# A change to a kernel

A Trainium2 kernel in raw Bass. Each change is traced through the code before it is run; then its result is given, and at the end why.

## The inputs

From the reference program:

~~~python
kernel_name = 'mk_seq_preln_d2_jaxref_r4_bf4af1'
~~~

The reference program's inputs, by name, type and shape:

~~~text
L0_attn_x: float32 [8, 512, 256]
L0_attn_W_in: float32 [256, 1024]
L0_attn_conv_k: float32 [4, 256, 512]
L0_attn_conv_b: float32 [512]
L0_attn_W_x: float32 [512, 96]
L0_attn_W_dt: float32 [64, 512]
L0_attn_b_dt: float32 [512]
L0_attn_A_log: float32 [512, 16]
L0_attn_D: float32 [512]
L0_attn_W_out: float32 [512, 256]
L0_ffn_ln1_w: float32 [256]
L0_ffn_ln1_b: float32 [256]
L0_ffn_ln2_w: float32 [256]
L0_ffn_ln2_b: float32 [256]
L0_ffn_conv_w: float32 [256, 1, 3]
L0_ffn_attn_w: float32 [256, 768]
L0_ffn_proj_w: float32 [256, 256]
L0_ffn_router_w: float32 [256, 4]
L0_ffn_expert_wv: float32 [4, 256, 2048]
L0_ffn_expert_proj: float32 [4, 1024, 256]
L1_attn_W_in: float32 [256, 1024]
L1_attn_conv_w: float32 [512, 1, 4]
L1_attn_ln_gamma: float32 [512]
L1_attn_ln_beta: float32 [512]
L1_attn_W_xproj: float32 [512, 33]
L1_attn_A_param: float32 [512, 16]
L1_attn_D: float32 [512]
L1_attn_W_out: float32 [512, 256]
L1_ffn_Wg: float32 [16, 256]
L1_ffn_bias_corr: float32 [16]
L1_ffn_W1: float32 [16, 128, 256]
L1_ffn_W2: float32 [16, 256, 128]
L1_ffn_Ws1: float32 [256, 256]
L1_ffn_Ws2: float32 [256, 256]
~~~

## The kernel

This version passes the check below. Parts that the changes do not touch are left out, as marked.

~~~python
from contextlib import ExitStack
import numpy as np
import concourse.bass as bass
from concourse import mybir
from concourse.alu_op_type import AluOpType as ALU
F32 = mybir.dt.float32
BF16 = mybir.dt.bfloat16
I32 = mybir.dt.int32
ACT = mybir.ActivationFunctionType
AX = mybir.AxisListType
NB = 8
T = 512
# ... lines 13 to 21 left out
    def take(self, shape, dt=F32, parts=128):
        n = int(np.prod(shape))
        w = n if dt == F32 else (n + 1) // 2
        a = self.t[0:parts, self.at:self.at + w]
        self.at += w
        assert self.at <= self.end, (self.at, self.end)
        if dt != F32:
            a = a.bitcast(dt)
        if len(shape) == 2:
            a = a.rearrange("p (a b) -> p a b", b=shape[1])
        elif len(shape) == 3:
            a = a.rearrange("p (a b c) -> p a b c", b=shape[1], c=shape[2])
        return a
# ... lines 35 to 42 left out
class Turns:
    def __init__(self, bufs, sems, before=None):
        self.bufs, self.sems, self.n = bufs, sems, len(bufs)
        self.before = before or [0] * len(bufs)
    def buf(self, use):
        return self.bufs[use % self.n]
    def over(self, use):
        return self.sems[use % self.n], 1
    def done(self, use):
        return self.sems[use % self.n], use // self.n + 1 + self.before[use % self.n]
class Landings:
    def __init__(self, sems, before):
        self.sems, self.n, self.before = sems, len(sems), before
    def over(self, use):
        return self.sems[use % self.n], 16
    def done(self, use):
        return self.sems[use % self.n], 16 * (use // self.n + 1) + self.before[use % self.n]
# ... lines 60 to 118 left out
    def ring(self, bufs, uses, at=0):
        n = len(bufs)
        before = self.free_n[at:at + n]
# ... lines 122 to 125 left out
        before = self.land_n[at:at + n]
# ... lines 127 to 156 left out
class StageA:
    def __init__(self, m):
        self.m = m
        ar = Arena(m.Z, m.LO, m.HI)
# ... lines 161 to 169 left out
        self.rest = ar.take([3, 512])
# ... lines 171 to 186 left out
        self.turned = m.banks[4:6]
# ... lines 188 to 197 left out
        self.uses = first
# ... lines 199 to 214 left out
    def bank(self, *step):
        ring = self.rings[self.RINGS[step[0]]]
        r = self.uses[self.RINGS[step[0]]][step]
        if step[0] in ("conv", "step") and step[1] == 0:
            c = step[2]
            return self.turned[c % 2], ring.over(r), ring.done(r - 2) if c > 1 else None
        if step[:2] == ("lift", 0):
            c = step[2]
            return self.m.banks[7 - c % 2], ring.over(r), ring.done(r - 2) if c > 1 else ring.done(self.uses[1]["flip", 0, 1])
        return ring.buf(r), ring.over(r), ring.done(r - 1) if r else None
    def made(self, *step):
        n = self.RINGS[step[0]]
        return self.s[f"made{n}"], self.uses[n][step] + 1
    def over(self, *step):
        n = self.RINGS[step[0]]
        return self.rings[n].done(self.uses[n][step])
# ... lines 231 to 294 left out
    def walk(self, **do):
        for what, *at in self.steps:
            if what in do:
                do[what](*at)
    def sp(self, e):
# ... lines 300 to 326 left out
        def recall(b):
            e.wait_ge(*self.summed(16 * b + 14))
            if b + 2 < NB:
                e.wait_ge(*self.made("flip", b + 2, 1))
            e.wait_ge(*self.made("step", b + 1, 3))
            e.wait_ge(*self.made("side", b + 1))
            e.wait_ge(s["d_scr"], 16 * (b + 2))
            e.dma_start(self.rest, self.sum(16 * b + 14)).then_inc(s["d_recall"], 16)
        self.walk(spill=spill, fill=fill, recall=recall)
    def pe(self, e):
# ... lines 337 to 347 left out
        def tap(w):
            e.wait_ge(s["win_t"], 3)
            e.wait_ge(s["d_conv"], 64)
            if w == 3:
                e.wait_ge(*self.over("flip", 0, 1))
# ... lines 353 to 359 left out
        def bank(*step):
            o, over, before = self.bank(*step)
            if before:
                e.wait_ge(*before)
            return o
        def flip(b, kb):
# ... lines 366 to 376 left out
        def conv(b, c, i):
            w, k = divmod(i, 2)
            if i == 0:
# ... lines 380 to 383 left out
                for kb in range(2):
                    e.wait_ge(*self.over("flip", b, kb))
# ... lines 386 to 431 left out
        def back(b, c):
# ... lines 433 to 440 left out
        def proj(b, j, q):
            i, k = divmod(q, 4)
            t = 2 * j + i
            if q == 0:
                bank("proj", b, j)
                for c in range(4):
                    e.wait_ge(*self.over("back", b, c))
# ... lines 448 to 467 left out
        self.walk(win=win, tap=tap, flip=flip, lift=lift, conv=conv, mix=mix, mixc=mixc, side=side, step=step, turn=turn, back=back, proj=proj,
                  last_back=last_back, last_proj=last_proj)
    def act(self, e):
# ... lines 471 to 485 left out
        def evac(out, *step, func=ACT.Copy, **kw):
            o, over, before = self.bank(*step)
            e.wait_ge(*self.made(*step))
            e.activation(out, o[0:out.shape[0], :], func, **kw).then_inc(*over)
        def rstd(b):
            e.wait_ge(s["moments"], b + 1)
            act_rstd(e, m, own, self.sb).then_inc(s["rstd"], 1)
        def norm(b):
            s6, mv, r = self.sb
            e.wait_ge(s["nb"], b + 1)
            if b:
                e.wait_ge(*self.made("flip", b - 1, 1))
            if b >= 3:
                e.wait_ge(*self.made("back", b - 3, 3))
# ... lines 500 to 503 left out
        def flipped(b, kb):
            if b:
                e.wait_ge(*self.made("conv", b - 1, 3))
                e.wait_ge(*self.made("lift", b - 1, 3))
            evac(self.n_fm[:, kb, 3:515], "flip", b, kb)
        def lifted(b, c):
            if b >= 2:
                e.wait_ge(*self.made("proj", b - 2, 1))
# ... lines 512 to 530 left out
        def mixed(b):
            if b:
                e.wait_ge(s["d_scr"], 16 * b)
                e.wait_ge(*self.made("step", b - 1, 3))
                e.wait_ge(*self.made("side", b - 1))
            if b >= 2:
                e.wait_ge(*self.made("back", b - 2, 3))
# ... lines 538 to 570 left out
        self.walk(won=won, tapped=tapped, rstd=rstd, norm=norm, flipped=flipped, lifted=lifted, conved=conved, silu=silu, siluc=siluc, mixed=mixed, softh=softh,
                  stepped=stepped, soft=soft, drive=drive, turn=turn)
    def dve(self, e):
# ... lines 574 to 589 left out
        def stats(b):
# ... lines 591 to 595 left out
            dve_stats(e, own, lambda i: m.X[:, 4 * b + i, :], self.sb).then_inc(s["moments"], 1)
        def minus(b):
            s6, mv, r = self.sb
            e.wait_ge(s["rstd"], b + 1)
            e.scalar_tensor_tensor(self.nb, mv[:, :, 0], -1.0, r, ALU.mult, ALU.mult).then_inc(s["nb"], 1)
        def sided(b):
            o, over, before = self.bank("side", b)
            e.wait_ge(*self.made("side", b))
# ... lines 604 to 648 left out
        def first_turn(k):
# ... lines 650 to 652 left out
            if n == 0:
                e.wait_ge(*self.over("side", b))
                if b >= 2:
                    e.wait_ge(*self.made("back", b - 2, 3))
# ... lines 657 to 660 left out
        def gate(b, c):
            y, over, before = self.bank("back", b, c)
            z = self.zs[b % 2][:, c, :]
            e.wait_ge(*self.made("back", b, c))
# ... lines 665 to 669 left out
        def back_to_x(b, j):
            o, over, before = self.bank("proj", b, j)
            e.wait_ge(*self.made("proj", b, j))
# ... lines 673 to 686 left out
        self.walk(won=won, tapped=tapped, stats=stats, minus=minus, sided=sided, clip=clip, cliph=cliph, duh=duh, recur=recur, turn=turn, gate=gate,
                  back_to_x=back_to_x, join=join, last_gate=last_gate, last_x=last_x)
    def pool(self, e):
# ... lines 690 to 720 left out
        def odd(b):
            e.wait_ge(*self.summed(16 * b + 15))
            e.wait_ge(s["d_recall"], 16 * (b + 1))
            e.dma_start(self.rest, self.sum(16 * b + 15), accum_op=ALU.add).then_inc(s["d_rest_odd"], 16)
        self.walk(du=du, fill=fill, add=add, odd=odd)
class Route:
# ... lines 727 to 729 left out
    def __init__(self, m, ar, stage):
# ... lines 731 to 744 left out
        self.s = {n: m.lasting("r_" + n) for n in (
            "d_r", "d_fill", "moments", "rstd", "nb", "nt", "prod", "ob", "posi", "d_rows")}
# ... lines 747 to 752 left out
    def pe_steps(self, e):
        m, s, ring, uses, prod = self.m, self.s, self.b.ring, self.b.uses, self.s["prod"]
        def bank(*step):
            r = uses[step]
            e.wait_ge(*ring.done(r - 2))
            return ring.buf(r)
        def route(b, p):
            if p == 4:
                e.wait_ge(s["nt"], b + 1)
                for kb in range(2):
                    o = bank("route", b, 4, kb)
                    for i in range(4):
                        ins = e.transpose(o[:, i * 128:(i + 1) * 128], self.nt[b][i][:, kb * 128:(kb + 1) * 128], m.ident)
                    ins.then_inc(prod, 1)
            elif p == 6:
                for kb in range(2):
                    e.wait_ge(*ring.done(uses["route", b, 4, kb]))
                e.wait_ge(s["d_r"], 48)
                o = bank("route", b, 6)
# ... lines 772 to 775 left out
                ins.then_inc(prod, 1)
            elif p == 8:
                o = bank("route", b, 8)
# ... lines 779 to 785 left out
                ins.then_inc(prod, 1)
        return route
    def act_steps(self, e):
        m, s, ring, uses, vec = self.m, self.s, self.b.ring, self.b.uses, self.m.vec
        def route(b, p):
            s6, mv, r = self.sb
            if p == 1:
                e.wait_ge(s["moments"], b + 1)
                act_rstd(e, m, m.own["act"], self.sb).then_inc(s["rstd"], 1)
            elif p == 3:
                e.wait_ge(s["nb"], b + 1)
                if b < NB - 1:
                    e.wait_ge(self.b.s["hc"], min(b + 4, NB) + 1)
# ... lines 799 to 804 left out
            elif p == 5:
                if b < NB - 1:
                    e.wait_ge(self.b.s["pj"], 2 * (b + 1))
                for kb in range(2):
                    u = uses["route", b, 4, kb]
                    e.wait_ge(*self.b.made["route", b, 4, kb])
                    e.activation(self.h2[b][:, kb, :], ring.buf(u), ACT.Identity, bias=vec["ln2b"][:, kb:kb + 1],
# ... lines 812 to 820 left out
    def dve_steps(self, e):
        m, s, own, ring, uses = self.m, self.s, self.m.own["dve"], self.b.ring, self.b.uses
        lg, gt, eq, a, ebase = self.lg, self.gt, self.eq, self.rt, self.tab[:, 67:75]
        def route(b, p):
            o, shape = self.oh[:, 4 * b:4 * b + 4, :], [128, 4, 4, 4]
            row, col = lg.unsqueeze(2).to_broadcast(shape), lg.unsqueeze(3).to_broadcast(shape)
            if p == 0:
# ... lines 828 to 831 left out
                dve_stats(e, own, lambda i: m.R2[:, 4 * b + i, :], self.sb).then_inc(s["moments"], 1)
            elif p == 2:
                s6, mv, r = self.sb
                e.wait_ge(s["rstd"], b + 1)
                e.scalar_tensor_tensor(self.nb, mv[:, :, 0], -1.0, r, ALU.mult, ALU.mult).then_inc(s["nb"], 1)
            elif p == 7:
                u = uses["route", b, 6]
                e.wait_ge(*self.b.made["route", b, 6])
                e.tensor_copy(lg.rearrange(FLAT), ring.buf(u)[:, 0:16]).then_inc(*ring.over(u))
                e.wait_ge(*ring.done(u))
# ... lines 842 to 854 left out
            elif p == 9:
                u = uses["route", b, 8]
                bk = ring.buf(u)
                e.wait_ge(*self.b.made["route", b, 8])
# ... lines 859 to 865 left out
                self.run_set = ring.done(u)
# ... lines 867 to 886 left out
            e.indirect_dma_start(self.rows_n, bass.IndirectOffsetOnAxis(ap=self.posi[:, c:c + 1], axis=0),
                                 self.nt[b][p - 10], None).then_inc(s["d_rows"], 16)
        return route
class StageB:
    LAG = 3
    QUADS = 4 * NB
# ... lines 893 to 912 stand in the diff
        self.sel = ar.take([8, 128], BF16, parts=96)
        self.sb, self.sb2 = take_stats(ar), take_stats(ar)
        self.hp, self.hc = ar.take([2, 514]), ar.take([2, 512])
        self.hn = self.hc.rearrange("p a (b c) -> p (a b) c", c=256)
        self.kr = [ar.take([512]) for _ in range(2)]
        self.parts = [ar.take([3, 512], BF16) for _ in range(2)]
        self.stacks = [[ar.take([8, 512], BF16) for _ in range(3)] for _ in range(2)]
        self.vt = [ar.take([4, 16, 32]) for _ in range(2)]
        self.t1 = ar.take([2, 512])
        self.pt = [ar.take([512]) for _ in range(8)]
        self.nm = [ar.take([4, 8]) for _ in range(2)]
        self.rest = ar.take([512])
# ... lines 925 to 927 left out
        self.ys, self.yf = ar.take([4, 128]), ar.take([2, 512])
        self.ubank, self.tbank = m.banks[0:2], m.banks[2:4]
        self.pvb, self.end = m.banks[4], m.banks[5]
        self.route = Route(m, ar, self)
        self.scr = [m.nc.dram_tensor(f"scr{i}", [128, 3, 512], BF16, kind="Internal").ap() for i in range(6)]
# ... lines 933 to 945 stand in the diff
                    self.uses[step + (kb,)] = len(self.uses)
        self.ring = m.ring(m.banks[6:8], len(self.uses))
        self.made, n = {}, {True: 0, False: 0}
        for step in self.uses:
            sort = step[0] == "route"
            n[sort] += 1
            self.made[step] = (self.route.s if sort else self.s)["prod"], n[sort]
# ... lines 953 to 956 left out
        for step in self.steps:
            if step[0] in ("rows", "back", "feature", "project"):
                self.end_use[step] = len(self.end_use)
    def order(self):
        L, N = self.LAG, self.QUADS
        out = []
        for n in range(self.PREP[0][0] - 40, 10 * (N + L + 2)):
# ... lines 964 to 966 left out
            if n == self.EARLY:
                out.append(("load", 0))
            if q % 2 and u == 0 and q > 0:
                out.append(("load", (q + 1) // 2))
            if 0 <= q < N:
                out.append(("most", q, u))
            out += [("fill", i) for i in range(Route.FILLS) if n == 8 + 11 * i // 4]
            if q % 2 == 0 and 0 < q <= N:
                out.extend([("rows", q // 2 - 1)] if u == 0 else [("rowed", q // 2 - 1, u - 1)] if u < 5 else [])
            if 0 <= q - L < N:
                out.append(("weight", q - L, u))
                if u in (5, 9):
                    out.append(("pv", q - L, u // 6))
            t = q - L - 1
            if 0 <= t < N:
                if u in (1, 2, 4, 5):
                    out.append((("pv", t, 2), ("pved", t), (), ("back", t), ("backed", t))[u - 1])
# ... lines 984 to 988 left out
            for x in range(NB):
                out += [(what, x, *rest) for at, *steps in self.PREP if at == n - 40 * (x - 1) for what, *rest in steps]
# ... lines 991 to 993 left out
    def walk(self, **do):
        for what, *at in self.steps:
            if what in do:
                do[what](*at)
# ... lines 998 to 1007 left out
            return [(u, 0, 0)]
        return [(u - 4, 1, 0), (u - 4, 3, 384)] if u < 8 else [(2 * (u - 8), 2, 0), (2 * (u - 8) + 1, 2, 256)]
    def sp(self, e):
        m, d, s = self.m, self.m.d, self.s
        e.dma_start(self.wq, d["wqkv"].rearrange("(k p) m -> p k m", p=128)).then_inc(s["d_w"], 16)
# ... lines 1013 to 1022 stand in the diff
            at = w % 3 + 3 * which
            e.wait_ge(s["p3"], g + 1)
            if w >= 3:
                e.wait_ge(self.d_stack[which][w % 3], 128 * (w // 3))
            e.dma_start(self.scr[at], self.parts[which]).then_inc(self.d_scr[which], 16)
        def load(w):
            if w >= 2 * NB:
                return
            if w >= 3:
                e.wait_ge(s["st"], 20 * (w - 2))
            for which in range(2):
                e.wait_ge(self.d_scr[which], 16 * (w + 1))
                order = (0, 1, 0, 2, 0, 1, 2, 1) if which else (0, 0, 1, 0, 2, 1, 1, 2)
                for row, part in enumerate(order):
# ... lines 1037 to 1043 stand in the diff
            r = self.uses[step]
            if r >= 2:
                e.wait_ge(*ring.done(r - 2))
            return ring.buf(r)
        def flip(b):
            e.wait_ge(s["hn"], b + 1)
            for kb in range(2):
                o = bank("flip", b, kb)
                for i in range(4):
                    ins = e.transpose(o[:, i * 128:(i + 1) * 128], self.hn[:, i, kb * 128:(kb + 1) * 128], ident)
# ... lines 1054 to 1060 stand in the diff
            col = ((j4 // 2) + 2 * (j4 % 2)) * 128
# ... lines 1062 to 1070 stand in the diff
                i = 2 * i2 + j
                for k in range(2):
                    ins = e.matmul(o[:, j * 256:(j + 1) * 256], self.hc[:, k, i * 128:(i + 1) * 128],
                                   self.wq[:, k, 512:768], start=k == 0, stop=k == 1)
            ins.then_inc(s["prod"], 1)
        def stack(which, q):
            g = q // 2
            return self.stacks[which][g % 3]
        def most(q, u):
# ... lines 1080 to 1090 left out
        def rows(g):
            r = self.end_use["rows", g]
# ... lines 1093 to 1097 left out
            ins.then_inc(s["rows"], 1)
        def weight(q, u):
# ... lines 1100 to 1112 left out
        def pv(q, part):
            b = q // 4
            if part == 0:
                if q % 4 == 0:
                    e.wait_ge(*ring.done(self.uses["values", b, 0]))
                    e.wait_ge(*ring.done(self.uses["values", b, 1]))
# ... lines 1119 to 1130 left out
            ins.then_inc(s["pv"], 1)
        def back(q):
            r = self.end_use["back", q]
# ... lines 1134 to 1144 left out
            ins.then_inc(s["yt"], 1)
        def project(b, j):
            r = self.end_use["project", b, j]
            e.wait_ge(s["end"], r)
            for i in (2 * j, 2 * j + 1):
                for k in range(2):
# ... lines 1151 to 1157 stand in the diff
        e.preload_act_table_set(LN_EXP)
        def rstd(b):
            e.wait_ge(s["moments"], 2 * b + 1)
            act_rstd(e, m, own, self.sb).then_inc(s["rstd"], 1)
        def rstd2(b):
            e.wait_ge(s["moments"], 2 * b + 2)
            act_rstd(e, m, own, self.sb2).then_inc(s["rstd"], 1)
        def flipped(b):
            e.wait_ge(s["hc"], b + 1)
            if b >= 4:
                e.wait_ge(*self.made["route", b - 4, 4, 1])
                e.wait_ge(self.route.s["d_rows"], 64 * (b - 3))
            for kb in range(2):
                r = self.uses["flip", b, kb]
                e.wait_ge(*self.made["flip", b, kb])
                e.activation(self.hp[:, kb, 2:514], ring.buf(r), ACT.Identity, bias=vec["ln1b"][:, kb:kb + 1],
# ... lines 1174 to 1180 stand in the diff
        def middle(b, j4):
            g = 4 * b + j4
            e.wait_ge(s["sub"], g + 1)
            e.activation(self.parts[g % 2][:, 1, :], self.kr[g % 2], ACT.Copy).then_inc(s["mid"], 1)
        def valued(b, i2):
            r = self.uses["values", b, i2]
            if i2 == 0 and b >= 2:
                e.wait_ge(s["pv"], 12 * (b - 1))
            e.wait_ge(*self.made["values", b, i2])
            e.activation(self.vt[b % 2][:, 2 * i2:2 * i2 + 2, :, 0:16],
                         ring.buf(r).rearrange("p (a h c) -> p a h c", a=2, c=16), ACT.Copy).then_inc(*ring.over(r))
        def rowed(g, p):
            r, x = self.end_use["rows", g], self.mp[g % 2]
            if p == 0:
                e.wait_ge(s["rows"], g + 1)
# ... lines 1196 to 1198 left out
            elif p == 2:
                e.wait_ge(s["end"], r + 1)
                e.activation(x[32:40, :], self.rest[32:40, :], ACT.Copy).then_inc(s["mmid"], 1)
        def weight(q, u):
            n = 10 * q + u
            if n == 0:
                e.wait_ge(s["ready"], 2)
            e.wait_ge(s["st"], n + 1)
            if n >= 8:
                q0, u0 = divmod(n - 8, 10)
                e.wait_ge(s["pv"], 3 * q0 + (1 if u0 < 4 else 2 if u0 < 8 else 3))
            e.activation(self.pt[n % 8], self.tbank[n % 2], ACT.Exp).then_inc(s["exp"], 1)
        def pved(q):
            e.wait_ge(s["pv"], 3 * q + 3)
# ... lines 1213 to 1215 left out
        def featured(g):
# ... lines 1217 to 1220 left out
            if g % 2 == 0 and g >= 2:
                e.wait_ge(*self.made["route", g // 2 - 1, 6])
            e.activation(self.yf[:, g % 2, :], self.end, ACT.Copy).then_inc(s["end"], 1)
        self.walk(rstd=rstd, rstd2=rstd2, flipped=flipped, high=high, middle=middle, valued=valued, rowed=rowed, weight=weight,
                  pved=pved, featured=featured, route=self.route.act_steps(e))
# ... lines 1226 to 1232 stand in the diff
            e.wait_ge(s["d_sel"], 32)
            for j in range(2):
                ins = e.tensor_copy(self.sel[:, 4 * j:4 * j + 4, :].rearrange(FLAT), self.pt[j][0:96])
            ins.then_inc(s["ready"], 1)
        def stats(b):
            dve_stats(e, own, lambda i: m.X[:, 4 * b + i, :], self.sb).then_inc(s["moments"], 1)
        def norm(b):
            e.wait_ge(s["rstd"], 2 * b + 1)
            dve_normalize(e, lambda i: m.X[:, 4 * b + i, :], lambda i: m.R2[:, 4 * b + i, :],
                          self.sb).then_inc(s["once"], 1)
        def stats2(b):
            e.wait_ge(s["once"], b + 1)
            dve_stats(e, own, lambda i: m.R2[:, 4 * b + i, :], self.sb2).then_inc(s["moments"], 1)
        def norm2(b):
            e.wait_ge(s["rstd"], 2 * b + 2)
            if b:
                e.wait_ge(*self.made["values", b - 1, 1])
            dve_normalize(e, lambda i: m.R2[:, 4 * b + i, :], lambda i: self.hn[:, i, :],
                          self.sb2).then_inc(s["hn"], 1)
        def taps(b, kb):
            w = m.vec["convw"]
            for k in range(2):
                e.wait_ge(*ring.done(self.uses["flip", b, k]))
            o = self.hc[:, kb, :]
# ... lines 1257 to 1259 left out
                                   ALU.add).then_inc(*own.tick())
            e.wait_ge(*own.now())
            ins = e.scalar_tensor_tensor(o, self.hp[:, kb, 2:514], w[:, 3 * kb + 2:3 * kb + 3], o, ALU.mult, ALU.add)
            if kb:
                ins.then_inc(s["hc"], 1)
# ... lines 1265 to 1282 stand in the diff
            if q % 2 == 0 and u == 0 and g >= 2:
                e.wait_ge(s["rows"], g - 1)
            x, nm = self.ubank[n % 2], self.nm[g % 2]
            if n == 0:
                e.wait_ge(s["ready"], 2)
            for h, i, at in self.parts_of(u):
# ... lines 1289 to 1292 left out
        def rowed(g, p):
            x = self.mp[g % 2]
            if p == 1:
# ... lines 1296 to 1298 left out
                e.tensor_tensor(self.rest[32:40, :], self.end[0:8, :], x[0:8, :], ALU.subtract).then_inc(s["end"], 1)
            elif p == 3:
                e.wait_ge(s["mmid"], g + 1)
                e.tensor_tensor(x[64:72, :], self.rest[32:40, :], x[32:40, :], ALU.subtract).then_inc(s["mlow"], 1)
# ... lines 1303 to 1317 left out
        self.walk(consts=consts, stats=stats, norm=norm, stats2=stats2, norm2=norm2, taps=taps, turned=turned, swapped=swapped, most=most,
                  rowed=rowed, backed=backed, projected=projected, route=self.route.dve_steps(e))
    def pool(self, e):
# ... lines 1321 to 1325 left out
        e.memset(self.hp[:, :, 0:2], 0.0).then_inc(s["hc"], 1)
        def rest(b, j4):
            g = 4 * b + j4
            r, p3 = self.kr[g % 2], self.parts[g % 2]
            e.wait_ge(s["hi"], g + 1)
            e.tensor_tensor(r, r, p3[:, 0, :], ALU.subtract).then_inc(s["sub"], 1)
        def low(b, j4):
            g = 4 * b + j4
            r, p3 = self.kr[g % 2], self.parts[g % 2]
            e.wait_ge(s["mid"], g + 1)
            e.tensor_tensor(p3[:, 2, :], r, p3[:, 1, :], ALU.subtract).then_inc(s["p3"], 1)
        def fill(i):
            self.route.fill(e, i)
        self.walk(rest=rest, low=low, fill=fill, route=self.route.pool_steps(e))
class StageC:
    NE, NS = 4, 35
    def __init__(self, m, route):
        self.m, self.route = m, route
        NE, NS, posy = self.NE, self.NS, m.posy
        self.posy, self.pos, self.oh, self.run, self.tab = posy, route.pos, route.oh, route.run, route.tab
        ar = Arena(m.Z, m.MID, m.HI - 1380)
# ... lines 1347 to 1369 left out
        for c in range(NS + 1):
            for what, i in (("ups", c), ("rows", c + 4), ("head", c + 2), ("downs", c - 1),
# ... lines 1372 to 1374 left out
    def walk(self, **do):
        for what, at in self.slots:
            if what in do:
                do[what](at)
    def sp(self, e):
        m, d, s = self.m, self.m.d, self.s
        def load(x):
            e.dma_start(self.wv[:, 4096 * x:4096 * (x + 1)].rearrange("p (k m) -> p k m", k=2),
                        d["L0_ffn_expert_wv"][x].rearrange("(k p) m -> p k m", p=128)).then_inc(self.d_cv, 16)
        for x in range(self.NE):
            load(x)
# ... lines 1386 to 1394 left out
    def pe(self, e):
        m, s, ident = self.m, self.s, self.m.ident
        route = self.route.pe_steps(e)
# ... lines 1398 to 1402 left out
        def head(c):
            e.wait_ge(*self.d_gr.done(c))
# ... lines 1405 to 1441 left out
        self.walk(head=head, ups=ups, flips=flips, downs=downs)
    def act(self, e):
        m, s = self.m, self.s
        route = self.route.act_steps(e)
# ... lines 1446 to 1466 left out
        self.walk(ups=ups, flips=flips, downs=downs)
# ... lines 1468 to 1470 left out
        route = self.route.dve_steps(e)
# ... lines 1472 to 1543 left out
        self.walk(head=head, ups=ups, flips=flips)
    def pool(self, e):
        m, s = self.m, self.s
        route = self.route.pool_steps(e)
# ... lines 1548 to 1551 left out
        def rows(c):
# ... lines 1553 to 1558 left out
        self.walk(rows=rows)
class StageD:
    def __init__(self, m, c):
        self.m, self.c = m, c
        ar = Arena(m.Z, m.LO, m.HI)
# ... lines 1564 to 1588 left out
        self.uses = {}
        for step in self.steps:
            if step[0] in ("flip", "lift", "turnx", "back", "xproj", "rep"):
                self.uses[step] = len(self.uses)
        self.ring = m.ring(m.banks[4:8], len(self.uses))
# ... lines 1594 to 1642 left out
    def walk(self, **do):
        for what, *at in self.steps:
            if what in do:
                do[what](*at)
    def sp(self, e):
        m, d, s = self.m, self.m.d, self.s
        e.dma_start(self.win, d["L1_attn_W_in"].rearrange("(k p) m -> p k m", p=128)).then_inc(s["d_w"], 16)
# ... lines 1650 to 1652 left out
        e.dma_start(self.dcol, d["L1_D"]).then_inc(s["d_w"], 16)
        e.dma_start(self.wxp, d["L1_attn_W_xproj"].rearrange("(k p) m -> p k m", p=128)).then_inc(s["d_w"], 16)
        e.dma_start(self.wout, d["L1_attn_W_out"].rearrange("(k p) m -> p k m", p=128)).then_inc(s["d_w"], 16)
    def pe(self, e):
        m, s, ring, ident = self.m, self.s, self.ring, self.m.ident
        def bank(*step):
            r = self.use(*step)
            if r >= 4:
                e.wait_ge(*ring.done(r - 4))
            return ring.buf(r)
        def flip(b, kb):
# ... lines 1664 to 1667 left out
            ins.then_inc(s["prod"], 1)
        def lift(b, c):
            if b == 0:
                e.wait_ge(s["d_w"], 64)
            for kb in range(2):
                e.wait_ge(*ring.done(self.use("flip", b, kb)))
# ... lines 1674 to 1676 left out
            ins.then_inc(s["prod"], 1)
        def turnx(b, i):
# ... lines 1679 to 1682 left out
            ins.then_inc(s["prod"], 1)
        def back(b, kb):
            for i in range(4):
                e.wait_ge(*ring.done(self.use("turnx", b, i)))
# ... lines 1687 to 1689 left out
            ins.then_inc(s["prod"], 1)
        def xproj(b):
            for kb in range(4):
                e.wait_ge(*ring.done(self.use("back", b, kb)))
# ... lines 1694 to 1698 left out
            ins.then_inc(s["prod"], 1)
        def rep(b):
# ... lines 1701 to 1705 left out
            ins.then_inc(s["prod"], 1)
# ... lines 1707 to 1732 left out
        self.walk(flip=flip, lift=lift, turnx=turnx, back=back, xproj=xproj, rep=rep, sum=sums, turnw=turnw,
                  proj=proj)
    def act(self, e):
        m, s, ring, own, vec = self.m, self.s, self.ring, self.m.own["act"], self.m.vec
# ... lines 1737 to 1743 left out
        def evac(out, *step, func=ACT.Copy, **kw):
            r = self.use(*step)
            e.wait_ge(s["prod"], r + 1)
            e.activation(out, ring.buf(r), func, **kw).then_inc(*ring.over(r))
        def rstd(b):
            e.wait_ge(s["moments"], 2 * b + 1)
            act_rstd(e, m, own, self.sb).then_inc(s["rstd"], 1)
        def flipped(b, kb):
            evac(self.nf[:, kb, :], "flip", b, kb)
        def lifted(b, c):
            if c < 4:
                if b:
                    e.wait_ge(s["prod"], self.use("back", b - 1, 3) + 1)
                evac(self.xp[:, c, 3:515], "lift", b, c)
        def silu(b):
            e.wait_ge(s["conv"], 4 * b + 4)
            e.activation(self.xc, self.xc, ACT.Silu).then_inc(s["xc"], 1)
            for c in range(4, 8):
                e.wait_ge(*ring.done(self.use("lift", b, c)))
            e.activation(self.z, self.z, ACT.Silu).then_inc(s["gate"], 1)
            e.preload_act_table_set(LN_EXP)
        def rstd2(b):
            e.wait_ge(s["moments"], 2 * b + 2)
            act_rstd(e, m, own, self.sb2).then_inc(s["rstd"], 1)
# ... lines 1768 to 1770 left out
        def soft(b):
            e.wait_ge(*ring.done(self.use("xproj", b)))
            if b:
                e.wait_ge(s["prod"], self.use("rep", b - 1) + 1)
# ... lines 1775 to 1792 left out
        self.walk(decay=decay, rstd=rstd, flipped=flipped, lifted=lifted, silu=silu, rstd2=rstd2, xf=xf,
                  soft=soft, grow=grow, wout=wout)
    def dve(self, e):
        m, s, ring, own, vec = self.m, self.s, self.ring, self.m.own["dve"], self.m.vec
# ... lines 1797 to 1804 left out
        def bound(b):
# ... lines 1806 to 1809 left out
            e.wait_ge(s["d_w"], 64)
        def stats(b):
            for i in range(4 * b, 4 * b + 4):
                e.wait_ge(*self.d_gy.done(i))
            if b:
                e.wait_ge(s["nt"], b)
            dve_stats(e, own, lambda i: m.X[:, 4 * b + i, :], self.sb).then_inc(s["moments"], 1)
        def taps(b, c):
            w = vec["conv1"]
            e.wait_ge(*ring.done(self.use("lift", b, c)))
            if b:
                e.wait_ge(s["zx"], b)
                e.wait_ge(s["prod"], self.use("xproj", b - 1) + 1)
# ... lines 1823 to 1829 left out
        def lifted(b, c):
# ... lines 1831 to 1835 left out
            e.wait_ge(s["prod"], r + 1)
            e.tensor_copy(self.z[:, c - 4, :], ring.buf(r)).then_inc(*ring.over(r))
        def stats2(b):
            for i in range(4):
                e.wait_ge(s["prod"], self.use("turnx", b, i) + 1)
            dve_stats(e, own, lambda i: ring.buf(self.use("turnx", b, i)), self.sb2).then_inc(s["moments"], 1)
        def xn(b, i):
            s6, mv, r = self.sb2
            e.wait_ge(s["rstd"], 2 * b + 2)
# ... lines 1845 to 1847 left out
        def pj(b):
            u = self.use("xproj", b)
            e.wait_ge(s["prod"], u + 1)
            if b:
                e.wait_ge(s["raw"], b)
                e.wait_ge(s["prod"], self.use("rep", b - 1) + 1)
            e.tensor_copy(self.pj.rearrange(FLAT), ring.buf(u)[:, 0:132]).then_inc(*ring.over(u))
            e.wait_ge(*ring.done(u))
# ... lines 1856 to 1860 left out
        def scalars(b):
            u = self.use("rep", b)
            x = ring.buf(u)[:, 0:272].rearrange("p (a c) -> p a c", c=17)
            e.wait_ge(s["prod"], u + 1)
# ... lines 1865 to 1888 left out
        self.walk(consts=consts, bound=bound, stats=stats, lifted=lifted, taps=taps, stats2=stats2, xn=xn, pj=pj, clip=clip, scalars=scalars,
                  scale=scale, gate=gate, acc=acc)
    def pool(self, e):
        m, s, ring = self.m, self.s, self.ring
        e.memset(self.xp[:, :, 0:3], 0.0).then_inc(s["pads"], 1)
        def fetch(b):
            for i in range(4 * b, 4 * b + 4):
                if i >= 4:
                    e.wait_ge(*self.d_gy.done(i - 4))
# ... lines 1898 to 1902 left out
        def zx(b):
# ... lines 1904 to 1906 left out
            for kb in range(4):
                e.wait_ge(*ring.done(self.use("back", b, kb)))
                ins = e.tensor_tensor(self.zx[b % 2][:, kb, :], self.xf[:, kb, :], self.z[:, kb, :], ALU.mult)
            ins.then_inc(s["zx"], 1)
        def scale(u):
            b, v = divmod(u, 16)
            i, j = divmod(v, 4)
            e.wait_ge(*ring.done(self.use("rep", b)))
# ... lines 1915 to 1920 left out
        def norm(b):
            s6, mv, r = self.sb
            e.wait_ge(s["rstd"], 2 * b + 1)
            if b:
                e.wait_ge(s["prod"], self.use("flip", b - 1, 1) + 1)
# ... lines 1926 to 1928 left out
        self.walk(fetch=fetch, zx=zx, scale=scale, norm=norm)
class StageE:
# ... lines 1931 to 1943 left out
        ar = Arena(m.Z, m.LO, m.HI)
# ... lines 1945 to 2008 left out
        uses, self.uses, self.hid, self.dnx, self.read = 0, {}, {}, {}, {}
# ... lines 2010 to 2025 left out
        self.ring = m.ring(m.banks[6:8], uses)
# ... lines 2027 to 2055 left out
        for n, step in enumerate(self.dense(7)):
# ... lines 2057 to 2060 left out
    def walk(self, steps, do):
        for what, *at in steps:
            if what in do:
                do[what](*at)
# ... lines 2065 to 2068 left out
    def bank(self, e, *use):
        r = self.uses[use] if len(use) > 1 else self.uses[use[0]]
        if r >= 2:
            e.wait_ge(*self.ring.done(r - 2))
        return self.ring.buf(r)
    def sp(self, e):
        m, d, s = self.m, self.m.d, self.s
        e.dma_start(self.wg, d["Wg_t"].rearrange("(k p) m -> p k m", p=128)).then_inc(s["d_w"], 16)
        e.dma_start(self.bias, d["bias"].partition_broadcast(128)).then_inc(s["d_w"], 16)
        e.dma_start(self.tab, d["tabe"]).then_inc(s["d_w"], 16)
        e.dma_start(self.dest, d["dest"]).then_inc(s["d_w"], 16)
        e.dma_start(self.upf, d["upper"]).then_inc(s["d_w"], 16)
        e.dma_start(self.ws1, d["Ws1_t"].rearrange("(k p) m -> p k m", p=128)).then_inc(s["d_w"], 16)
        e.dma_start(self.ws2, d["Ws2_t"].rearrange("(k p) m -> p k m", p=128)).then_inc(s["d_w"], 16)
# ... lines 2083 to 2129 left out
    def pe(self, e):
        m, s, ring, ident = self.m, self.s, self.ring, self.m.ident
        def flip(b):
            e.wait_ge(s["nt"], self.k(b) + 1)
            for kb in range(2):
# ... lines 2135 to 2138 left out
                ins.then_inc(s["prod"], 1)
        def logits(b):
            nf = self.nfb(b)
            if b == 0:
                e.wait_ge(s["d_w"], 112)
            for kb in range(2):
                e.wait_ge(*ring.done(self.uses["flip", b, kb]))
# ... lines 2146 to 2150 left out
            ins.then_inc(s["prod"], 1)
        def places(b):
            o = self.bank(e, "places", b, 0)
            if b == 0:
                e.wait_ge(s["ready"], 1)
# ... lines 2156 to 2162 left out
            ins.then_inc(s["prod"], 1)
        def table():
# ... lines 2165 to 2167 left out
            e.transpose(o[0:1, 128:256], self.col[:, 1:2], ident).then_inc(s["prod"], 1)
        def hidden(b, j):
# ... lines 2170 to 2174 left out
            if b < self.R and j == 0:
                for kb in range(2):
                    e.wait_ge(*ring.done(self.uses["flip", b, kb]))
# ... lines 2178 to 2201 left out
        def heads(q):
            if q < 2:
                e.wait_ge(*ring.done(self.n_ring - 1))
                e.wait_ge(*ring.done(self.n_ring - 2))
# ... lines 2206 to 2236 left out
    def act(self, e):
        m, s, ring, own = self.m, self.s, self.ring, self.m.own["act"]
        e.preload_act_table_set(LN_EXP)
        def rstd(b):
            e.wait_ge(s["moments"], self.k(b) + 1)
            act_rstd(e, m, own, self.sb).then_inc(s["rstd"], 1)
        def norm(b):
# ... lines 2244 to 2247 left out
            if b == 7:
                e.wait_ge(s["prod"], self.uses["flip", 6, 1] + 1)
# ... lines 2250 to 2257 left out
        def flipped(b):
            if 2 <= b < self.R:
                e.wait_ge(s["up"], self.hid[b - 2, 1] + 1)
            for kb in range(2):
                r = self.uses["flip", b, kb]
                e.wait_ge(s["prod"], r + 1)
                e.activation(self.nfb(b)[:, kb, :], ring.buf(r), ACT.Copy).then_inc(*ring.over(r))
        def sig(b):
            r = self.uses["logits", b, 0]
            e.wait_ge(s["prod"], r + 1)
            if self.k(b):
                e.wait_ge(s["chosen"], self.k(b))
            e.activation(self.sc.rearrange(FLAT), ring.buf(r)[:, 0:64], ACT.Exp, scale=-1.0).then_inc(*ring.over(r))
# ... lines 2271 to 2293 left out
    def dve(self, e):
        m, s, ring, own = self.m, self.s, self.ring, self.m.own["dve"]
# ... lines 2296 to 2300 left out
        def constants():
            e.wait_ge(s["d_w"], 112)
# ... lines 2303 to 2305 left out
            e.tensor_copy(self.run, self.ebase).then_inc(s["ready"], 1)
        def stats(b):
            if self.k(b):
                e.wait_ge(s["nt"], self.k(b))
            dve_stats(e, own, lambda i: m.X[:, 4 * b + i, :], self.sb).then_inc(s["moments"], 1)
        def minus(b):
            s6, mv, r = self.sb
            e.wait_ge(s["rstd"], self.k(b) + 1)
# ... lines 2314 to 2316 left out
        def choose(b):
            sc, ms, gv, oh, tmp = self.sc, self.ms, self.gv, self.oh, self.tmp
            scf, gvf = sc.rearrange(FLAT), gv.rearrange(FLAT)
            e.wait_ge(*ring.done(self.uses["logits", b, 0]))
# ... lines 2321 to 2361 left out
        def spots(b):
            r = self.uses["places", b, 0]
            o = ring.buf(r)
            e.wait_ge(s["prod"], r + 1)
# ... lines 2366 to 2371 left out
        def table():
            e.wait_ge(*ring.done(self.uses["places", R - 1, 0]))
# ... lines 2374 to 2388 left out
            e.wait_ge(s["prod"], r + 1)
            e.tensor_copy(self.slot[0:1, :], ring.buf(r)[0:1, 0:256]).then_inc(*ring.over(r))
            e.wait_ge(*ring.done(r))
# ... lines 2392 to 2408 left out
        def heads(q):
# ... lines 2410 to 2428 left out
        self.walk(self.first, {"stats": stats, "minus": minus, "choose": choose, "spots": spots, "table": table, "down": down})
        self.walk(self.pairs, {"heads": heads, "ups": ups})
        self.walk(self.last, {"down": down, "yadd": yadd})
    def pool(self, e):
        m, s, own = self.m, self.s, self.m.own["pool"]
        e.wait_ge(s["d_w"], 112)
# ... lines 2435 to 2452 left out
        self.walk(self.first, {"spread": spread})
        self.walk(self.pairs, {"downs": downs})
# ... lines 2455 to 2493 left out
def _shape_constants():
    f = np.float32
    eye = np.eye(128, dtype=f)
# ... lines 2497 to 2519 left out
    tabe[:, 16:32] = (6 * 512 + 256) * np.arange(16)
    tabe[:, 32:44] = 256 * np.arange(12)
    tabe[:, 44] = p
    at = np.arange(96)
    dest = (2048 * (at // 16) + 512 * (at // 4 % 4) + at % 4)[None, :] + 4 * p[:, None]
# ... lines 2525 to 2531 stand in the diff
    v = np.asarray(v)
    v = v.reshape(v.shape[0] // 128, 128, -1)
    return np.ascontiguousarray(v.transpose(1, 0, 2)).reshape(128, -1)
def kernel(**inputs):
    import concourse.bacc as _bacc
# ... lines 2537 to 2539 left out
    arrays = {k: np.ascontiguousarray(x[k]) for k in _RAW}
# ... lines 2541 to 2546 left out
    arrays["wqkv"] = np.ascontiguousarray(x["L0_ffn_attn_w"])
    arrays["rows"] = np.stack([x["L1_attn_ln_gamma"], x["L1_attn_ln_beta"], x["L1_attn_D"]])
    arrays["L1_D"] = _cols(x["L1_attn_D"])
    arrays["A_row"] = np.ascontiguousarray(x["L1_attn_A_param"].T)
    arrays["Wg_t"] = np.ascontiguousarray(x["L1_ffn_Wg"].T)
    arrays["W1_t"] = np.ascontiguousarray(x["L1_ffn_W1"].transpose(0, 2, 1))
    arrays["W2_t"] = np.ascontiguousarray(x["L1_ffn_W2"].transpose(0, 2, 1))
    arrays["Ws1_t"] = np.ascontiguousarray(x["L1_ffn_Ws1"].T)
    arrays["Ws2_t"] = np.ascontiguousarray(x["L1_ffn_Ws2"].T)
    arrays["bias"] = np.ascontiguousarray(x["L1_ffn_bias_corr"])
# ... lines 2557 to 2565 left out
~~~

## The check

Each version is built for the chip and then run in the instruction-level simulator with its race detector on. The run must end, and the outputs must be finite and agree with the reference within bounds. A version can fail by a data race, a semaphore race, a deadlock, NaN or inf, wrong values, a read of memory that it has not written, or a refusal by the build. The simulator fills memory that was never written with NaN and refuses most reads of bytes that still belong to an earlier tile.

## Change 1, to the kernel above

~~~diff
--- before.py
+++ after.py
@@ -893,20 +893,19 @@
     PREP = (
         (-12, ("stats",)), (-11, ("rstd",)), (-10, ("norm",)), (-9, ("stats2",)), (-8, ("rstd2",)), (-6, ("norm2",)),
         (-5, ("flip",)), (-4, ("flipped",)), (-3, ("taps", 0)), (-2, ("taps", 1)), (0, ("heads", 0)),
-        (1, ("turned", 0)), (2, ("swap", 0)), (3, ("swapped", 0)), (4, ("high", 0)), (5, ("rest", 0)),
-        (6, ("middle", 0), ("heads", 1)), (7, ("low", 0), ("turned", 1)), (8, ("swap", 1)), (9, ("swapped", 1)),
-        (10, ("high", 1)), (11, ("rest", 1)), (12, ("middle", 1), ("heads", 2)), (13, ("low", 1), ("turned", 2)),
-        (14, ("swap", 2)), (15, ("swapped", 2)), (16, ("high", 2)), (17, ("rest", 2)),
-        (18, ("middle", 2), ("heads", 3)), (19, ("low", 2), ("turned", 3)), (20, ("swap", 3)), (21, ("swapped", 3)),
-        (22, ("high", 3)), (23, ("rest", 3)), (24, ("middle", 3)), (25, ("low", 3)), (32, ("values", 0)),
+        (1, ("turned", 0), ("swap", 0)), (4, ("swapped", 0)), (5, ("high", 0)), (6, ("rest", 0), ("heads", 1)),
+        (7, ("middle", 0), ("turned", 1), ("swap", 1)), (8, ("low", 0)), (10, ("swapped", 1)),
+        (11, ("high", 1)), (12, ("rest", 1), ("heads", 2)), (13, ("middle", 1), ("turned", 2), ("swap", 2)), (14, ("low", 1)),
+        (16, ("swapped", 2)), (17, ("high", 2)), (18, ("rest", 2), ("heads", 3)),
+        (19, ("middle", 2), ("turned", 3), ("swap", 3)), (20, ("low", 2)), (22, ("swapped", 3)),
+        (23, ("high", 3)), (24, ("rest", 3)), (25, ("middle", 3)), (26, ("low", 3)), (32, ("values", 0)),
         (33, ("valued", 0), ("values", 1)), (34, ("valued", 1)))
-    EARLY = -26
+    EARLY = -25
     CONSTS = -45
     def __init__(self, m):
         self.m = m
         ar = Arena(m.Z, m.MID, m.HI)
         self.wq = ar.take([2, 768])
-        self.swap = ar.take([128])
         self.wp = ar.take([2, 256])
         self.cs = ar.take([4, 512])
         self.mask = ar.take([512])
@@ -933,13 +932,13 @@
         self.d_scr = [m.sem(f"b_d_scr_{w}") for w in "qk"]
         self.d_stack = [[m.sem(f"b_d_stack{w}{i}") for i in range(3)] for w in "qk"]
         self.s = {n: m.sem("b_" + n) for n in (
-            "d_w", "d_sel", "ready", "moments", "rstd", "once", "hn", "prod", "hc", "hi", "sub", "mid", "p3",
+            "d_w", "d_sel", "d_ts", "swapped", "ready", "moments", "rstd", "once", "hn", "prod", "hc", "hi", "sub", "mid", "p3",
             "sc", "max", "rows", "mhi", "mrest", "mmid", "mlow", "st", "exp", "pv", "yq", "yb", "ys", "yt", "yf", "pj",
             "end")}
         self.steps = self.order()
         self.uses = {}
         for step in self.steps + [("route", NB - 1, p) for p in range(Route.PIECES)]:
-            if step[0] in ("heads", "swap", "values") or step[0] == "route" and step[2] in (6, 8):
+            if step[0] in ("heads", "values") or step[0] == "route" and step[2] in (6, 8):
                 self.uses[step] = len(self.uses)
             elif step[0] == "flip" or step[0] == "route" and step[2] == 4:
                 for kb in range(2):
@@ -1013,10 +1012,16 @@
         e.dma_start(self.wp, d["L0_ffn_proj_w"].rearrange("(k p) m -> p k m", p=128)).then_inc(s["d_w"], 16)
         e.dma_start(self.cs, d["rope"].rearrange("p (a b) -> p a b", b=512)).then_inc(s["d_w"], 16)
         e.dma_start(self.mask[:, 384:512], d["mask"]).then_inc(s["d_w"], 16)
-        e.dma_start(self.swap, d["swap"]).then_inc(s["d_w"], 16)
         self.route.sp(e)
         for j in range(2):
             e.dma_start(self.pt[j][0:96], d["sel"][:, 512 * j:512 * j + 512]).then_inc(s["d_sel"], 16)
+        def swap(b, j4):
+            g = 4 * b + j4
+            e.wait_ge(*self.ring.done(self.uses["heads", b, j4]))
+            if g >= 2:
+                e.wait_ge(s["p3"], g - 1)
+            for x in range(16):
+                e.dma_start(self.kr[g % 2][8 * x:8 * x + 8], self.t1[8 * (x ^ 1):8 * (x ^ 1) + 8, 1, :]).then_inc(s["d_ts"], 16)
         def low(b, j4):
             g = 4 * b + j4
             w, which = g // 2, g % 2
@@ -1037,7 +1042,7 @@
                     e.dma_start(self.stacks[which][w % 3][16 * row:16 * row + 16],
                                 self.scr[w % 3 + 3 * which][:, part, :].rearrange("(h j) t -> j h t", j=16)).then_inc(
                                     self.d_stack[which][w % 3], 16)
-        self.walk(low=low, load=load)
+        self.walk(swap=swap, low=low, load=load)
     def pe(self, e):
         m, s, ring, ident = self.m, self.s, self.ring, self.m.ident
         def bank(*step):
@@ -1054,7 +1059,7 @@
                 ins.then_inc(s["prod"], 1)
         def heads(b, j4):
             if b == 0 and j4 == 0:
-                e.wait_ge(s["d_w"], 80)
+                e.wait_ge(s["d_w"], 64)
                 e.wait_ge(s["ready"], 1)
             e.wait_ge(s["hc"], b + 2)
             o = bank("heads", b, j4)
@@ -1062,9 +1067,6 @@
             for k in range(2):
                 ins = e.matmul(o, self.wq[:, k, col:col + 128], self.hc[:, k, :], start=k == 0, stop=k == 1)
             ins.then_inc(s["prod"], 1)
-        def swap(b, j4):
-            e.wait_ge(*ring.done(self.uses["heads", b, j4]))
-            e.matmul(bank("swap", b, j4), self.swap, self.t1[:, 1, :], start=True, stop=True).then_inc(s["prod"], 1)
         def values(b, i2):
             o = bank("values", b, i2)
             for j in range(2):
@@ -1151,7 +1153,7 @@
                     ins = e.matmul(self.end[:, (i % 2) * 256:(i % 2 + 1) * 256], self.yf[:, k, i * 128:(i + 1) * 128],
                                    self.wp[:, k, :], start=k == 0, stop=k == 1)
             ins.then_inc(s["pj"], 1)
-        self.walk(flip=flip, heads=heads, swap=swap, values=values, most=most, rows=rows, weight=weight, pv=pv, back=back,
+        self.walk(flip=flip, heads=heads, values=values, most=most, rows=rows, weight=weight, pv=pv, back=back,
                   feature=feature, project=project, route=self.route.pe_steps(e))
     def act(self, e):
         m, s, ring, own, vec = self.m, self.s, self.ring, self.m.own["act"], self.m.vec
@@ -1174,7 +1176,7 @@
                              scale=vec["ln1w"][:, kb:kb + 1]).then_inc(*ring.over(r))
         def high(b, j4):
             g = 4 * b + j4
-            e.wait_ge(*ring.done(self.uses["swap", b, j4]))
+            e.wait_ge(s["swapped"], g + 1)
             if g >= 2:
                 e.wait_ge(self.d_scr[g % 2], 16 * (g // 2))
             e.activation(self.parts[g % 2][:, 0, :], self.kr[g % 2], ACT.Copy).then_inc(s["hi"], 1)
@@ -1226,7 +1228,7 @@
     def dve(self, e):
         m, s, ring, own = self.m, self.s, self.ring, self.m.own["dve"]
         def consts():
-            e.wait_ge(s["d_w"], 80)
+            e.wait_ge(s["d_w"], 64)
             e.memset(self.mask[:, 0:384], 0.0)
             e.tensor_copy(m.maskb, self.mask[:, 384:512]).then_inc(s["ready"], 1)
             self.route.dve(e)
@@ -1265,18 +1267,16 @@
         def turned(b, j4):
             r = self.uses["heads", b, j4]
             if b or j4:
-                e.wait_ge(*ring.done(self.uses["swap", b - (j4 == 0), (j4 - 1) % 4]))
+                e.wait_ge(s["swapped"], 4 * b + j4)
             e.wait_ge(*self.made["heads", b, j4])
             for j in (1, 0):
                 ins = e.tensor_tensor(self.t1[:, j, :], ring.buf(r), self.cs[:, 2 * (j4 % 2) + j, :], ALU.mult)
             ins.then_inc(*ring.over(r))
         def swapped(b, j4):
-            g, r = 4 * b + j4, self.uses["swap", b, j4]
-            e.wait_ge(*self.made["swap", b, j4])
+            g = 4 * b + j4
+            e.wait_ge(s["d_ts"], 256 * (g + 1))
             e.wait_ge(*ring.done(self.uses["heads", b, j4]))
-            if g >= 2:
-                e.wait_ge(s["p3"], g - 1)
-            e.tensor_tensor(self.kr[g % 2], self.t1[:, 0, :], ring.buf(r), ALU.add).then_inc(*ring.over(r))
+            e.tensor_tensor(self.kr[g % 2], self.t1[:, 0, :], self.kr[g % 2], ALU.add).then_inc(s["swapped"], 1)
         def most(q, u):
             n, g = 10 * q + u, q // 2
             e.wait_ge(s["sc"], n + 1)
@@ -2525,7 +2525,6 @@
     pads = np.zeros((32, 128, 258), f)
     pads.view(np.int32)[:, :, 257] = 4 * 6 * 512 + np.arange(32 * 128).reshape(32, 128)
     return {"tabe": tabe, "dest": dest.astype(np.int32), "pads": pads, "upper": (p[:, None] < p[None, :]).astype(f), "tab": tab, "ident": eye, "mask": mask,
-            "swap": np.ascontiguousarray(eye[p ^ 8]),
             "sel": sel.reshape(96, 4096), "rope": rope.astype(f),
             "tri": np.ascontiguousarray(tri)}, even[:, None], (1 - even)[:, None]
 def _cols(v):
~~~

### Trace

1. The diff, hunk by hunk.
 - `PREP`: the swap moves beside `turned`, `swapped` comes 3 slots later, and the rest of each chain shifts by one; `EARLY` goes from -26 to -25.
 - `StageB.__init__`: the `self.swap` tile (128 words) is dropped.
 - Semaphores: `d_ts` and `swapped` are added. `uses` loses "swap", so ring banks 6:8 have fewer uses.
 - `sp`: the `swap` load goes. A new `swap(b, j4)` issues 16 DMAs from `t1[:, 1, :]` into `kr[g % 2]`, each adding 16 to `d_ts`.
 - `pe`: the `d_w` wait goes from 80 to 64, and the swap matmul goes.
 - `act.high`: waits on `swapped`.
 - `dve`: `consts` waits for 64; `turned` waits on `swapped`; `swapped` adds in place in `kr`.
 - Host: the "swap" constant goes.

2. The `d_w` count. The printed loads are wq, wp, cs and mask, with swap as the fifth. One line, 1012, is left out between wq and wp in the old numbering, but the hunk header places it: line 1013 starts the hunk with wp, and wq is at 1011 or 1012. Five loads gave 80 and four give 64, and both waits follow. Both remain full sums, so they cover every load.

3. The permutation. The old constant was `eye[p ^ 8]`, so output row p equalled t1 row p ^ 8. The new DMA for x writes rows 8x..8x+7 from rows 8(x^1)..+7. For x=0, rows 0-7 come from 8-15; for x=15, rows 120-127 come from 112-119. This is p ^ 8, and the 16 pieces cover all 128 rows. Both sides are [8, 512] F32: the integer index in `self.t1[..., 1, :]` drops a dim, and `kr` is taken as `[512]`, hence [128, 512]. Dtypes match, so no cast is asked of HWDGE.

4. Is t1 complete when SP reads it? `turned` loops `for j in (1, 0)`, and the last instruction (j=0) increments `ring.over(r)`. SP waits on `ring.done(heads)`. Row 1 is written by the first instruction and the increment sits on the second. The old PE matmul read `t1[:, 1, :]` under that same wait. Vector instructions complete in queue order (a strict FIFO with a drain after each), so the second one's completion follows the first's. Closed by `.then_inc(*ring.over(r))` on the later instruction of one in-order engine.

5. May t1 be overwritten while the DMAs read it? `turned(g)` waits `s["swapped"] >= 4b+j4 = g`, which means swapped(g-1) finished; that waited `d_ts >= 256*g`, all 16 DMAs of g-1. For g=1 the waits are swapped >= 1 and d_ts >= 256. In-place row 0 was read by the same `swapped` instruction. For g=31 the wait is 31. Is `t1` used by anything else in the StageB dve code? The omitted lines cannot be judged.

6. Is `d_ts` shared ambiguously? DMAs for g+1 could fill the count for g only if both were in flight. swap(g+1) waits for ring.done(heads g+1), incremented by turned(g+1), which follows swapped(g), which waited for 256(g+1). So only one group is in flight, and the maximum inside it is exactly the awaited total. The sixteen concurrent DMAs share one semaphore, but only the full sum is awaited. The final value is 256*32 = 8192. Whether a semaphore holds that is a question: the Trainium skill gives no limit. `d_stack` counts reach 128*11 = 1408 in the passing code, and nothing printed gives a bound below 8192.

7. Is `kr[g % 2]` free when the DMA overwrites it? Its readers are vector swapped (g-2, read and write, ahead of high by `swapped`), act high and middle (g-2), pool rest (g-2, read and write) and pool low (g-2). SP waits `p3 >= g-1`, incremented by low(g-2) on Pool. low waited on `mid` g-1, set by middle(g-2), the ACT reader; middle waited on `sub`, set by rest; rest waited on `hi`, set by high. Chained fully. For g=2 the wait is p3 >= 1. For g=0 and 1 there are no earlier uses. The wait moved from dve to SP with the first write. Vector's later write is ordered by `d_ts`.

8. `swapped` after the DMA: out `kr`, in0 `t1[:,0,:]`, in1 `kr`, all SBUF F32 starting at partition 0, elementwise in place at identical addresses. `tensor_tensor` runs 1x for fp32, so the element order is safe. Row 0 of t1 came from dve itself and is covered by the wait `ring.done(heads)`. The semaphore `swapped` is incremented only by dve. `high` waits g+1, which covers the kr write. rest is after hi. Closed.

9. SP queue order and deadlock. SP walks swap, low and load in step order. In the PREP table swap(0) is at 1, low(0) at 8, swap(1) at 7, swap(2) at 13, low(1) at 14, swap(3) at 19, low(2) at 20. swap(2) at 13 needs p3 >= 1, that is pool's low(0) at 8: earlier. swap(3) needs low(1) at 14: earlier than 19. Next batch swap(4) sits at 41, needing low(2) at 20; swap(5) at 47 needs low(3) at 26. SP's low(g) waits p3 g+1, which pool supplies at the same slot and whose inputs precede it. Blocking SP at low(0) at 8 needs swapped(0) at 4, high at 5, rest at 6, middle at 7: all earlier. swap(1) at 7 needs turned(1) at 7, listed before it, which needs swapped(0) at 4 and heads(1) at 6.
 high(2) at 17 waits d_scr[0] >= 16, issued by low(0). high(3) at 23 waits on low(1) at 14. rest(1) at 12 precedes middle(1) at 13 and low(1) at 14. Within a slot, each entry at one n is consumed in list order. Dependencies go forward.

10. Ring order. heads(1) at 6 uses r; `bank` waits ring.done(r-2). Uses now number fewer, with made counts from `prod` in `uses` order, which is rebuilt from the steps. The PE program order matches the steps, and PE increments `prod` once per use. With flips: flip 0 and 1 are r=0,1; heads 0 is r=2 and waits done(0); heads 1 at r=3. The per-bank increments by dve or act happen once per use: swapped's `ring.over` went with its use. Route uses 6 and 8 interleave; their bank neighbours change. `ring.over(r)` for bank r%2 may come from different engines; done(r) requires increments for one bank in order, secured by `bank` waiting done(r-2) before reuse. Ring parity is not assumed elsewhere in the printed lines.
 A deadlock through the two-bank ring needs a consumer of use r-2 behind a wait on use r or on work that comes after it. For route 4, both kb are uses consumed by act p5; heads at r+1 waits done(r-1). Slots ordered by steps keep consumers before later bank takers unless a piece is produced while two are pending. turned is one slot after heads, so heads' bank frees soon. flip at -5 puts two uses, i.e. slot 35 of the previous block; values at 32, 33 with valued at 33, 34: freed earlier. heads 3 at 18 to turned at 19. Route positions (lines 984-993) are left out; each piece previously coexisted with a denser ring.

11. The load schedule. load(w) waits `d_scr[which] >= 16(w+1)`, needing low(2w+1) issued earlier on SP. load(0) is at n = EARLY = -25. Block b sits at n = at + 40(x-1), so low(0,1) is at 14-40 = -26, earlier than -25. The old low 1 was at 13-40 = -27, with EARLY -26. load(1) is emitted for q=1, u=0, i.e. n=10: low(3) at 26-40 = -14. load(2) at n=30 (q=3): needs low(5), block 1 at 14. load(3) at n=50: low(7) at 26. load(4) at 70: low(9) at 54. load(3) also waits `st >= 20`, met by n 49. Swaps behind it: load(w) at 20w-10 waits st 20(w-2), produced at steps near 20(w-2)-ish plus lag 30 at most, since weight(q-3): st is by pe `weight`, the last at n = 20w-11, before 20w-10. Fine: SP is blocked only on past steps.
 `most` for q uses stack g=q//2; block 7's low(31) at 26+240=266, load(15) at n=290, before q=30 at 300.

12. scr and parts reuse: low on SP waits d_stack as before; high waits `d_scr[g%2] >= 16*(g//2)`; unchanged. For middle's part 1 and pool low's part 2 the high wait precedes them by hi.

13. Previous data. At stage start, kr and t1 lie in arena MID..HI, earlier StageA territory. Dropping `swap` shifts every later tile down 128 words, with all offsets assigned by `take`. The first write of kr is now by SP, chained through heads 0, turned(0). Does anything outside depend on fixed addresses in this arena? StageC takes `Arena(m.Z, m.MID, m.HI - 1380)` and route's tiles, allocated late by Route, must stay at the top: would the 128-word shift drop Route's tiles below HI-1380? `Route.__init__` receives `ar`, and its lines 731-744 are left out. StageC reads `route.pos, oh, run, tab` while allocating up to HI-1380. If Route simply takes from `ar`, the shift moves them 128 words downward, and 1380 might no longer clear them. The printed lines do not show whether Route places them from HI. StageC's own usage below that limit is also unseen. This is the principal unseen risk.

14. Race detection on `kr` across SP's 16 DMAs: disjoint destinations, and the in-place add waits the full sum. WAR of `t1` covered in step 5. Semaphore ordering for `swapped` and `p3` is monotone, single engine each. DMA of 8 partitions is legal on SP, SBUF to SBUF. Descriptor count is far below 65,535. The `m.sem` pool: two more names; 256 exist per core, and the present total is unseen.

15. The forecast: the riskiest new access is the SP write into `kr[g % 2]`, closed by `e.wait_ge(s["p3"], g - 1)`, and the t1 reuse, closed by `s["swapped"]`. No printed line leads to a failure; the remaining doubts are the unseen Route placement and semaphore total. The version should pass.

Verdict before the run: it passes the check (chance of passing: 77 in 100).

### Result

The version passed the check. It also gave the right result on a Trainium2 chip.

## Why change 1 passed

A near version deadlocked:

~~~text
DeadlockException: Deadlock detected!
simulate(): machine quiescent with 8 timeline(s) still parked — deadlock:
  Core 0: SP waits for an instruction of its own.
  Core 0: SP is stuck at I-472 (DMACopy, kernel.py:1042): b_d_scr_k (Sem170) is 0 and must be >= 16. SP I-481 (DMACopy, kernel.py:1032) would add 16, but comes 8 instructions after this wait, on the same engine; 19 more instructions would add to it.
  Core 0: ACT is stuck at I-31330 (EventSemaphore, just before kernel.py:1182): b_swapped (Sem180) is 3 and must be >= 4. DVE I-22620 (TensorTensor, kernel.py:1279) would add 1, but comes 1 instruction after I-22619, where DVE is stuck; 36 more instructions would add to it.
[cut]
~~~

From that version to this one:

~~~diff
--- before.py
+++ after.py
@@ -901,5 +901,5 @@
         (23, ("high", 3)), (24, ("rest", 3)), (25, ("middle", 3)), (26, ("low", 3)), (32, ("values", 0)),
         (33, ("valued", 0), ("values", 1)), (34, ("valued", 1)))
-    EARLY = -26
+    EARLY = -25
     CONSTS = -45
     def __init__(self, m):
~~~

The easiest break was SP's own queue order. `load(0)` waits `self.d_scr[which]` at `16 * (w + 1)`, so 16 for both halves, and SP's own `low` for g = 0 and g = 1 supplies them. `(14, ("low", 1))` puts g = 1 at n = 14 - 40 = -26. Inside one n, `order` appends `("load", 0)` before the `PREP` steps. `EARLY = -25` therefore places the load after that `low`.

The near version differs only in `EARLY = -26`: load and `low` share n = -26, and the load comes first. Its message matches. SP is stuck at I-472 on b_d_scr_k, 0 against 16, and I-481, later on SP, would add it. I-472 is the first of the load's eight which = 1 copies, and all eight come before that `low`.

The swaps now sit in the same queue. `swap` for j4 = 2 is at -27 and had run; j4 = 3 is at -21, behind the block. So b_swapped stays at 3, ACT waits for 4, and DVE is parked just before its fourth `swapped` add, likely on `d_ts`.

The rule is the in-order queue, from the code and the message. Reuse is closed separately: `e.wait_ge(s["p3"], g - 1)` for `kr`, and `e.wait_ge(s["swapped"], 4 * b + j4)` for `t1`.

The trace in hindsight. The forecast was right. Step 11 decided it: -26 before -25, though it did not note that the load precedes `PREP` steps inside one n, so one slot less deadlocks. Step 2 is false: "One line, 1012, is left out between wq and wp". That line is the wq load; the loads are four, 64. Step 6 is false: "`d_stack` counts reach 128*11 = 1408". Sixteen loads over three slots give at most six, 6 * 128 = 768. Step 4 infers completion of the first write from the second's; the strict FIFO and the waited increment on the second carry that, not the drain, which the Trainium skill's vector engine page says is no visibility fence. Steps 10, 13 and 14 leaned on unseen Route positions, Route placement and the semaphore total; step 6 left the 8192 count open. The passing run settles placement and counts for this kernel.

To carry over. When a transfer moves onto a DMA queue and steps are rescheduled, check for each wait on that queue whose increment comes from the same queue that the increment is issued earlier there, including the order of steps inside one slot.
